# A change to a kernel

A Trainium2 kernel in raw Bass. Each change is traced through the code before it is run; then its result is given, and at the end why.

## The inputs

From the reference program:

~~~python
kernel_name = 'mk_early_fusion_embed_d1_tok_img256_r4_73974f'
~~~

The reference program's inputs, by name, type and shape:

~~~text
x: float32 [64, 64, 64, 3]
x_txt: int32 [64, 77]
L0_tok_fc0_w: float32 [3, 32]
L0_tok_fc0_b: float32 [32]
L0_tok_ln0_g: float32 [32]
L0_tok_ln0_b: float32 [32]
L0_tok_w1r: float32 [4, 32, 32, 12, 12]
L0_tok_w1i: float32 [4, 32, 32, 12, 12]
L0_tok_w2r: float32 [4, 32, 32, 12, 12]
L0_tok_w2i: float32 [4, 32, 32, 12, 12]
L0_tok_conv_w: float32 [4, 32, 32]
L0_tok_conv_b: float32 [4, 32]
L0_tok_ln_g: float32 [4, 32]
L0_tok_ln_b: float32 [4, 32]
L0_tok_fc1_w: float32 [32, 128]
L0_tok_fc1_b: float32 [128]
L0_tok_fc2_w: float32 [128, 64]
L0_tok_fc2_b: float32 [64]
L0_tok_fc3_w: float32 [64, 1]
L0_tok_fc3_b: float32 [1]
L0_txt_token_emb: float32 [8000, 64]
L0_txt_instr_emb: float32 [1024, 64]
L0_txt_arg_emb: float32 [1024, 64]
L0_txt_gamma: float32 [64]
L0_txt_beta: float32 [64]
L0_attn_W_qkv: float32 [192, 64]
L0_attn_W_proj: float32 [64, 64]
L0_attn_b_proj: float32 [64]
L0_attn_temperature: float32 [1]
L0_ffn_route_id: int32 [64]
L0_ffn_Wi: float32 [128, 64]
L0_ffn_bi: float32 [128]
L0_ffn_Wr: float32 [2, 16, 128, 128]
L0_ffn_br: float32 [2, 16, 128]
L0_ffn_Ws: float32 [2, 1, 128, 128]
L0_ffn_bs: float32 [2, 1, 128]
L0_ffn_Wo: float32 [64, 128]
L0_ffn_bo: float32 [64]
~~~

## The kernel

This version passes the check below. Parts that the changes do not touch are left out, as marked.

~~~python
import numpy as np
import concourse.bass as bass
from concourse import mybir
from contextlib import ExitStack
F32 = mybir.dt.float32
I32 = mybir.dt.int32
ALU = mybir.AluOpType
ACT = mybir.ActivationFunctionType
AX = mybir.AxisListType
IMGS, Y, X, C = 64, 64, 64, 32
PAIRS = IMGS // 2
KX, KYH = 12, 12
KY = 2 * KYH
MODES = KYH * KX
LAYERS = 4
CH = C // 2
STEM = 0
COUPLES = PAIRS // 2
TRIG = 2 * KX
EPS = 1e-5
TXT = 77
TOK = Y + TXT
# ... lines 23 to 29 stand in the diff
    eng.wait_ge(sem, value)
def waits_apart(eng, passed):
    eng.sem_inc(passed, 1)
def couple(step, i, per, pairs=2):
    for p in range(pairs):
        for j in range(per):
            step(i, p, j)
def each_step(eng, step, drain, per):
    couple(step, 0, per)
    couple(step, 1, per)
    with eng.Fori(2, COUPLES - 1) as i:
        couple(step, i, per)
    couple(step, COUPLES - 1, per)
    couple(step, COUPLES, per, drain)
def behind(i, p, j, lag, per):
    n, j = divmod(per * p + j - lag, per)
    i, p = i + n // 2, n % 2
    if isinstance(i, int) and not 0 <= i < COUPLES:
        return None
    return i, p, j
def token_network(nc, t, tokens):
    with ExitStack() as ctx:
        def sb(name, shape, dt=F32):
            return ctx.enter_context(nc.sbuf_tensor(name, shape, dt))
        def sem(name):
            return ctx.enter_context(nc.semaphore(name))
        h_dram = nc.dram_tensor("h_scratch", [PAIRS, 128, 16 * 128], F32).ap()
        g_dram = nc.dram_tensor("g_scratch", [IMGS, KY, 2, 2, 6 * CH * 2], F32).ap()
        wsb = sb("wsb", [128, MODES, 2, C])
        xsb = sb("xsb", [128, MODES, IMGS])
        hc = [sb(f"hc{p}", [128, 16, 128]) for p in range(2)]
        ho = [sb(f"ho{h}", [128, 8, 128]) for h in range(2)]
        hp = [sb(f"hp{p}", [128, 2, C, 2, 16]) for p in range(2)]
# ... lines 63 to 68 left out
        var = [sb(f"var{u}", [128, 16]) for u in range(2)]
        rstd = [sb(f"rstd{u}", [128, 16]) for u in range(2)]
# ... lines 71 to 81 stand in the diff
        gbx = sb("gbx", [128, LAYERS, 2, C])
        dyi = sb("dyi", [128, 2, 32])
# ... lines 84 to 88 left out
        cb = sb("cb", [64, LAYERS, C])
# ... lines 90 to 93 left out
        stem_gb = sb("stem_gb", [128, 4])
# ... lines 95 to 104 left out
        tstat = sb("tstat", [128, TH])
        tmhalf = sb("tmhalf", [128, TH])
        PAD = 64
        add = [a1[:, b, 0:PAD + TXT] for b in range(2)]
# ... lines 109 to 115 left out
        ps = ctx.enter_context(nc.psum_tensor("ps", [128, 8, 512], F32))
# ... lines 117 to 129 left out
        passed = sem("passed")
# ... lines 131 to 138 left out
        main_ready = sem("main_ready")
# ... lines 140 to 143 left out
        dc_ready = sem("dc_ready")
        rstd_ready = sem("rstd_ready")
        norm_ready = sem("norm_ready")
# ... lines 147 to 150 left out
        hc_ready = sem("hc_ready")
        a_psr = sem("a_psr")
        a_ready = sem("a_ready")
        x_psr = sem("x_psr")
        x_ready = sem("x_ready")
        z_psr = sem("z_psr")
        zb_ready = [sem(f"zb_ready{c}") for c in range(2)]
        zl_psr = sem("zl_psr")
        zl_ready = sem("zl_ready")
        h_out = [sem(f"h_out{h}") for h in range(2)]
        h_in = [[sem(f"h_in{p}{h}") for h in range(2)] for p in range(2)]
        gt_in = [sem(f"gt_in{p}") for p in range(2)]
        mix_ready = sem("mix_ready")
        gs_part = sem("gs_part")
        gs_ready = sem("gs_ready")
        g_out = [sem(f"g_out{n}") for n in range(ROWBUFS)]
# ... lines 167 to 178 left out
        tnorm = sem("tnorm")
        trstd_ready = sem("trstd_ready")
# ... lines 181 to 187 left out
        TNORM = 16
        NCONST = 16 * len(loads)
        NLATE = 16 * len(late_loads)
        def rank(s, g):
            return s * PAIRS + g
# ... lines 193 to 201 stand in the diff
            return tile[0:64 + 2 * TRIG].rearrange("k e (v c r) -> k c (e v) r", v=2, r=8)[:, c:c + n]
        def hp_unit(b, h, u):
            return hp[b][:, u, :, :, 8 * h:8 * h + 8].rearrange("p c v r -> p (c v) r")
        @block.sync
        def _(sp):
# ... lines 207 to 220 left out
            def load_w(s, i):
                if not (isinstance(i, int) and i == 0 and isinstance(s, int) and s == 0):
                    sp.wait_ge(w_cent, s * COUPLES + i)
                    waits_apart(sp, passed)
                sp.dma_start(wsb[:, bass.ds(i * WCH, WCH)], t["w"][bass.ds(s, 1), :, bass.ds(i * WCH, WCH)]
                             .rearrange("a p m s c -> (a p) m s c")).then_inc(w_in, 16)
            def h_half(g, h):
                return h_dram[bass.ds(g, 1), :, 1024 * h:1024 * h + 1024].rearrange("a p n -> (a p) n")
            def store_h(s, g, h):
# ... lines 230 to 236 stand in the diff
                for c in range(2):
# ... lines 238 to 243 stand in the diff
                    if p == 0 and h == 0:
                        load_w(0, i)
                    if h == 1 and (nxt := behind(i, p, 0, -4, 2)):
                        sp.wait_ge(main_ready, 2 * rank(0, g) + 2)
                        waits_apart(sp, passed)
# ... lines 249 to 303 stand in the diff
                            waits_apart(sp, passed)
# ... lines 305 to 311 stand in the diff
                        waits_apart(sp, passed)
                        for m in range(2):
                            for k in range(2):
                                for u in range(2):
                                    row = 32 * (2 * k + u)
# ... lines 317 to 321 left out
                    if isinstance(i, int) and i == COUPLES - 1 and p == 0 and h == 0:
                        sp.wait_ge(tnorm, TNORM)
# ... lines 324 to 331 stand in the diff
                sp.wait_ge(tok_out[p], 128 * COUPLES)
        @block.tensor
        def _(pe):
# ... lines 335 to 346 left out
            def widen(s, b, g, h):
# ... lines 348 to 359 left out
            def conv(s, b, g, h):
# ... lines 361 to 368 left out
                for r in range(8):
                    for u in range(2):
                        for m in range(2):
                            k = slice(64 * u, 64 * u + 64)
                            last = nc.tensor.matmul(main_ps(s, h, u)[64 * m:64 * m + 64, r:512:8],
                                                    hc[b][k, 8 * h + r, 64 * m:64 * m + 64], cwl[k],
                                                    start=False, stop=True, skip_group_check=True,
                                                    tile_position=(64 * u, 64 * m))
                last.then_inc(main_ready, 1)
            def modes(z, b, k, col):
                for c in range(2):
                    for u in range(2):
                        rows = slice(64 * c, 64 * c + 64)
                        last = nc.tensor.matmul(z[c][64 * u:64 * u + 2 * TRIG, 32 * col:32 * col + 32],
                                                gt[b][rows, :, :, :, k].rearrange("k m x s -> k (m x s)"), dyi[rows, u, :],
                                                start=True, stop=True, tile_position=(64 * c, 64 * u))
                return last
# ... lines 386 to 392 stand in the diff
                if end == 16:
                    last.then_inc(z_psr, 1)
            def i1_last(b, g, h, e):
                if h == 0 and e == 0:
                    pe.wait_ge(gt_ready, rank(LAYERS, g) - PAIRS + 1)
                if isinstance(g, int):
                    at_least(pe, zl_ready, 8 * g + 4 * h + 2 * e)
                waits_apart(pe, passed)
# ... lines 401 to 403 left out
            def turn(s, b, g, h, k):
# ... lines 405 to 422 left out
            def f1(s, b, g, j):
# ... lines 424 to 428 left out
                for k in range(8):
                    for a in range(2):
                        for u in range(2):
                            row = 64 * a + 32 * u
# ... lines 433 to 437 left out
            def f2(s, b, g, m):
# ... lines 439 to 449 left out
            def stem():
                def step(i, p, h):
# ... lines 452 to 458 left out
                    if old:
                        f1(STEM, old[1], 2 * old[0] + old[1], 2 * old[2] + 1)
                    if c := behind(i, p, h, 5, 2):
# ... lines 462 to 520 stand in the diff
                at_least(pe, a2_ready, n)
                pe.wait_ge(zl_ready, batches_before(g, h, k))
# ... lines 523 to 539 left out
            def fc3_rows(g, h):
                pe.wait_ge(a2_ready, 4 * g + 2 * h + 2)
                at_least(pe, hst_ready, 2 * g + h)
                for k in range(2):
                    for u in range(2):
                        row = 32 * (2 * k + u)
# ... lines 546 to 548 left out
            def loaded_last(b, g):
                return 8 * (g - b) + 16 + 16 * (LAYERS - 1) * PAIRS * (1 - b)
            def last_pass(s):
# ... lines 552 to 557 stand in the diff
                        if k == 0 and (d := where(i, p, h, 3)):
                            fc3_rows(*d)
                        if k == 1 and behind(i, p, h, 0, 2):
# ... lines 561 to 566 left out
                        if c:
                            turn_last(*c, k)
# ... lines 569 to 580 stand in the diff
            pe.wait_ge(zl_ready, 8)
            last_pass(LAYERS)
        @block.scalar
        def _(act):
            act.wait_ge(const_in, NCONST)
            act.wait_ge(consts_ready, CONSTS)
            def square(s, g, h, u):
                q = 2 * rank(s, g) + h
                act.wait_ge(main_ready, q + 1)
# ... lines 590 to 596 left out
            def gelu(s, g, h, u):
                if u == 0 and h == 0:
                    act.wait_ge(a_psr, 4 * rank(s, g))
                if u == 0 and h == 1:
                    act.wait_ge(t_ready, 4 * rank(s, g))
                act.wait_ge(zt_ready, 4 * (rank(s, g) - PAIRS) + 2 * h + u + 1)
                nc.scalar.activation(hp_unit(0, h, u), zt[h][:, u].rearrange("p (n r) -> p n r", r=8), ACT.Gelu
                                     ).then_inc(hp_ready, 1)
            def hc_copy(s, g, h, k):
                if k == 0:
                    at_least(act, h_out[h], 16 * rank(s, g))
                act.wait_ge(t_ready, 4 * rank(s, g) + 2 * h + k + 1)
                dst = ho[h][:, 4 * k:4 * k + 4].rearrange("p a n -> p (a n)")
                if s is STEM:
                    nc.scalar.activation(dst, t_mid, ACT.Identity, bias=stem_gb[:, 1:2], scale=stem_gb[:, 0:1]).then_inc(hc_ready, 1)
                else:
                    nc.scalar.copy(dst, t_mid).then_inc(hc_ready, 1)
            def stem_root(g, h):
                act.wait_ge(var_ready, 4 * g + 2 * h + 2)
                nc.scalar.activation(root[h][:], sums[h][:], ACT.Sqrt).then_inc(root_ready, 1)
            def affine(g, h, k):
# ... lines 618 to 624 stand in the diff
            def z_copy(s, g):
                act.wait_ge(z_psr, rank(s, g) - PAIRS + 1)
                nc.scalar.copy(z_part(zb[0], CH, CH), z_mid[1][0:64 + 2 * TRIG].rearrange("k (c e n) -> k c e n", c=CH, e=2)
                               ).then_inc(zb_ready[1], 1)
            def x_copy(s, g):
                act.wait_ge(x_psr, rank(s, g) + 1)
                dst, src = xsb[:, :, bass.ds(2 * g, 2)], x_ps.rearrange("p (m k) -> p k m", m=2)
                if s is STEM:
                    nc.scalar.activation(dst, src, ACT.Copy, scale=stem_gb[:, 2:3]).then_inc(x_ready, 1)
                else:
                    nc.scalar.copy(dst, src).then_inc(x_ready, 1)
            def gt_part1(s, g, c):
                if c == 0:
                    act.wait_ge(gt_in[0], 32 * (rank(s, g) - PAIRS + 1))
                src, dst = gt[0][64 * c:64 * c + KY], gt[0][64 * c + 32:64 * c + 32 + KY]
                nc.scalar.copy(dst[:, :, :, 0, :], src[:, :, :, 1, :])
                last = nc.scalar.mul(dst[:, :, :, 1, :], src[:, :, :, 0, :], -1.0)
                if c == 1:
                    last.then_inc(gt_ready, 1)
            def stem():
                def step(i, p, h):
                    g, t, old = 2 * i + p, where(i, p, h, 2), behind(i, p, h, 3, 2)
                    if behind(i, p, h, 0, 2):
# ... lines 648 to 704 stand in the diff
            def gelu1(g, h, k):
# ... lines 706 to 709 left out
            def gelu2(g, h, k):
                act.wait_ge(f2_psr, 4 * g + 2 * h + k + 1)
                at_least(act, f3_psr, 2 * g + h)
                nc.scalar.activation(a2[k][:], f2_ps, ACT.Gelu, bias=fc2b[:]).then_inc(a2_ready, 1)
            def last_pass(s):
# ... lines 715 to 726 left out
                each_step(act, step, 2, 2)
# ... lines 728 to 739 stand in the diff
            last_pass(LAYERS)
        @block.vector
        def _(dve):
            def text_rows():
                n = 0
                def link(*ins):
# ... lines 746 to 760 left out
                link(v.tensor_tensor(args, pos, top[b][:, PAD:], ALU.subtract))
                for half in range(2):
# ... lines 763 to 782 stand in the diff
            def text_end(n):
                v, wide = nc.vector, [128, TH, 64]
                if n == 0:
                    dve.wait_ge(trstd_ready, 1)
                    v.tensor_tensor(emb[:], emb[:], tstat[:].unsqueeze(2).to_broadcast(wide), ALU.mult).then_inc(tnorm, 1)
                if n == 1:
                    dve.wait_ge(tnorm, TNORM - 2)
                    v.tensor_tensor(emb[:], emb[:], txt_gb[:, 0:1, :].to_broadcast(wide), ALU.mult).then_inc(tnorm, 1)
                if n == 2:
                    dve.wait_ge(tnorm, TNORM - 1)
                    v.tensor_tensor(emb[:], emb[:], txt_gb[:, 1:2, :].to_broadcast(wide), ALU.add).then_inc(tnorm, 1)
# ... lines 794 to 866 left out
            def gain(s, g, h, u):
                z = zt[h][:, u].rearrange("p (c n) -> p c n", c=C)
                dve.wait_ge(norm_ready, 4 * rank(s, g) + 2 * h + u + 1)
                nc.vector.tensor_tensor(z, z, channels(s, 0).unsqueeze(2).to_broadcast([128, C, 16]), ALU.mult
                                        ).then_inc(gain_ready, 1)
            def bias(s, g, h, u):
                z = zt[h][:, u].rearrange("p (c n) -> p c n", c=C)
                dve.wait_ge(gain_ready, 4 * rank(s, g) + 2 * h + u + 1)
                nc.vector.tensor_tensor(z, z, channels(s, 1).unsqueeze(2).to_broadcast([128, C, 16]), ALU.add
                                        ).then_inc(zt_ready, 1)
            def z_copy(s, g):
                dve.wait_ge(z_psr, rank(s, g) - PAIRS + 1)
                nc.vector.tensor_copy(z_part(zb[0], 0, CH), z_mid[0][0:64 + 2 * TRIG].rearrange("k (c e n) -> k c e n", c=CH, e=2)
                                      ).then_inc(zb_ready[0], 1)
# ... lines 881 to 886 left out
            def gt_part1(b, g):
                dve.wait_ge(gt_in[b], 16 * (g - b) + 32 + 32 * (LAYERS - 1) * PAIRS * (1 - b))
                for c in range(2):
                    src, dst = gt[b][64 * c:64 * c + KY], gt[b][64 * c + 32:64 * c + 32 + KY]
                    nc.vector.tensor_copy(dst[:, :, :, 0, :], src[:, :, :, 1, :])
                    last = nc.vector.tensor_scalar(dst[:, :, :, 1, :], src[:, :, :, 0, :], -1.0, None, ALU.mult)
                last.then_inc(gt_ready, 1)
            def w_sum(s, i):
                dve.wait_ge(w_in, 16 * (COUPLES * s + i + 1))
                if not (isinstance(i, int) and i == 0 and s is STEM):
                    dve.wait_ge(w_cent, COUPLES * s + i)
                nc.vector.tensor_reduce(wmean[:], wsb[:, bass.ds(i * WCH, WCH)],
                                        axis=AX.X, op=ALU.add).then_inc(w_mean, 1)
            def stem():
                def step(i, p, h):
# ... lines 902 to 911 left out
                    if p == 0 and h == 1 and here:
                        w_sum(STEM, i)
                for i in range(2):
                    couple(step, i, 2)
# ... lines 916 to 961 stand in the diff
                        out_copy(*d, 1 - p if h else p)
                    if c:
                        normalise(s, *c, 1)
# ... lines 965 to 979 left out
            def out_copy(g, h, b):
                dve.wait_ge(f3_psr, 2 * g + h + 1)
# ... lines 982 to 1011 stand in the diff
                    z_copy_last(0, 0, h, e)
            gt_part1(1, 1)
            last_pass(LAYERS)
        @block.gpsimd
        def _(pool):
# ... lines 1017 to 1020 left out
            def rstds(s, g, h, u):
                pool.wait_ge(var_ready, 4 * rank(s, g) + 2 * h + u + 1)
                nc.gpsimd.tensor_tensor(rstd[u][:], var[u][:], mhalf[:], ALU.pow).then_inc(rstd_ready, 1)
            def w_centre(s, i):
                k = COUPLES * s + i
                chunk = wsb[:, bass.ds(i * WCH, WCH)]
# ... lines 1027 to 1029 left out
                waits_apart(pool, passed)
# ... lines 1031 to 1033 left out
                                        ALU.subtract).then_inc(w_sub, 1)
                pool.wait_ge(w_sub, 2 * k + 2)
# ... lines 1036 to 1049 stand in the diff
                    if i == 1:
# ... lines 1051 to 1058 stand in the diff
                                                       if at.start <= c < at.stop][0]
                    nc.gpsimd.indirect_dma_start(
                        out=dst, out_offset=None, in_=t[("token_emb", "instr_emb", "arg_emb")[k]],
# ... lines 1062 to 1070 stand in the diff
HEADS, HD = 8, 8
HID, EXPERTS = 128, 16
QPAD = 160
assert 3 * BLK == TOK and KEY0[2] + KEYS == TOK
def attention_and_experts(nc, t, tokens, out):
    with ExitStack() as ctx:
        def sb(name, shape, dt=F32):
            return ctx.enter_context(nc.sbuf_tensor(name, shape, dt))
        def sem(name):
            return ctx.enter_context(nc.semaphore(name))
# ... lines 1081 to 1127 left out
        ps = ctx.enter_context(nc.psum_tensor("pst", [128, 8, 512], F32))
# ... lines 1129 to 1622 left out
    out["stem_gb"] = np.stack([np.tile(np.repeat(sg, 2), 2), np.tile(np.repeat(sb_, 2), 2), np.tile(np.repeat(sg, 2), 2),
                               np.concatenate([np.stack([sb_, zero[0:C]], axis=1).reshape(64), zero])], axis=1)
# ... lines 1625 to 1696 left out
~~~

## The check

Each version is built for the chip and then run in the instruction-level simulator with its race detector on. The run must end, and the outputs must be finite and agree with the reference within bounds. A version can fail by a data race, a semaphore race, a deadlock, NaN or inf, wrong values, a read of memory that it has not written, or a refusal by the build. The simulator fills memory that was never written with NaN and refuses most reads of bytes that still belong to an earlier tile.

## Change 1, to the kernel above

~~~diff
--- before.py
+++ after.py
@@ -23,7 +23,7 @@
 TH = (TXT + 1) // 2
 GATHERS = 8
 WCH = MODES // COUPLES
-ROWBUFS = 4
+ROWBUFS = 6
 def at_least(eng, sem, value):
     if isinstance(value, int) and value <= 0:
         return
@@ -71,11 +71,11 @@
         mhalf = sb("mhalf", [128, 16])
         sums, root, inv, step = ([sb(f"{n}{h}", [128, 2, 16]) for h in range(2)] for n in ("sums", "root", "inv", "step"))
         wmean = sb("wmean", [128, WCH, 2])
-        gs = [sb(f"gs{n}", [2 * IMGS, 2, KX // 2, 2, CH]) for n in range(ROWBUFS)]
+        gs = [sb(f"gs{n}", [128, 2, KX // 2, 2, CH]) for n in range(ROWBUFS)]
         xin = [sb(f"xin{p}", [128, 2, 128]) for p in range(2)]
         a1 = sb("a1", [128, 4, 512])
         a2 = [sb(f"a2{k}", [128, 2, 512]) for k in range(2)]
-        hst = [wsb[:, 16 * p:16 * p + 16].rearrange("p m s c -> p (m s c)") for p in range(2)]
+        hst = [hp[p][:].rearrange("p u c v r -> p (u c v r)")[:, 0:1024] for p in range(2)]
         ident = sb("ident", [128, 128])
         d1 = sb("d1", [128, 2, 2 * KX, 2])
         cy = sb("cy", [128, KY])
@@ -193,9 +193,59 @@
         def where(i, p, h, lag):
             c = behind(i, p, h, lag, 2)
             return c and (2 * c[0] + c[1], c[2])
-        def stored(eng, s, r):
-            if r >= ROWBUFS:
-                eng.wait_ge(g_out[r % ROWBUFS], 32 * (KY // ROWBUFS * (s - 1) + r // ROWBUFS))
+        def mix_number(s, half):
+            return 2 * (s - 1) + half
+        def stored(eng, s, half, e):
+            uses = 2 * mix_number(s, half) + e // ROWBUFS
+            at_least(eng, g_out[e % ROWBUFS], 64 * uses)
+        def stored_all(eng, s, half):
+            for n in range(ROWBUFS):
+                eng.wait_ge(g_out[n], 128 * (mix_number(s, half) + 1))
+                waits_apart(eng, passed)
+        def mix_banks(s, half):
+            if isinstance(s, int) and half == 0 and s == 1:
+                return 5, 4, 7
+            if isinstance(s, int) and half == 1 and s == LAYERS:
+                return 2, 3, 4, 5
+            return 4, 5, 6, 7
+        def with_mix(eng, step, drain, mix):
+            couple(step, 0, 2)
+            couple(step, 1, 2)
+            with eng.Fori(2, COUPLES - 1) as i:
+                couple(step, i, 2)
+            couple(step, COUPLES - 1, 2)
+            mix()
+            couple(step, COUPLES, 2, drain)
+        def near(s, g, n):
+            if isinstance(g, int) and not 0 <= g + n < PAIRS:
+                if isinstance(s, int) and (g + n < 0 and s == 1 or g + n >= PAIRS and s == LAYERS - 1):
+                    return None
+                return (s - 1, g + n + PAIRS) if g + n < 0 else (s + 1, g + n - PAIRS)
+            return s, g + n
+        def layer_stream(eng, step, mix):
+            def body(s):
+                with eng.Fori(2, 8) as g:
+                    step(s, g)
+                mix(s, 1)
+                with eng.Fori(8, 14) as g:
+                    step(s, g, g - 8)
+                step(s, 14, 6)
+                with eng.Fori(15, 24) as g:
+                    step(s, g, g - 8)
+                mix(s + 1, 0)
+                with eng.Fori(24, 30) as g:
+                    step(s, g)
+                step(s, 30)
+                step(s, 31)
+            step(1, 0)
+            step(1, 1)
+            with eng.Fori(1, LAYERS - 1) as s:
+                body(s)
+                step(s + 1, 0)
+                step(s + 1, 1)
+            body(LAYERS - 1)
+            step(LAYERS - 1, 32)
+            step(LAYERS - 1, 33)
         def z_part(tile, c, n):
             return tile[0:64 + 2 * TRIG].rearrange("k e (c n) -> k c e n", n=16)[:, c:c + n]
         def z_part_last(tile, c, n):
@@ -230,7 +280,9 @@
                 sp.wait_ge(hc_ready, 4 * rank(s, g) + 2 * h + 2)
                 waits_apart(sp, passed)
                 sp.dma_start(h_half(g, h), ho[h][:].rearrange("p a n -> p (a n)")).then_inc(h_out[h], 16)
-            def load_h(b, g, h):
+            def load_h(b, s, g, h):
+                sp.wait_ge(h_out[h], 16 * (rank(s, g) - PAIRS + 1))
+                waits_apart(sp, passed)
                 sp.dma_start(hc[b][:, 8 * h:8 * h + 8, :].rearrange("p a n -> p (a n)"), h_half(g, h)
                              ).then_inc(h_in[b][h], 16)
             def load_gt(b, g):
@@ -238,6 +290,16 @@
                     sp.dma_start(gt[b][64 * c:64 * c + KY].rearrange("k m x s c -> k m (x s c)"),
                                  g_dram[bass.ds(2 * g, 2), :, c].rearrange("m k b n -> k m (b n)")
                                  ).then_inc(gt_in[b], 16)
+            def mix(s, half):
+                for e in range(KY // 2):
+                    sp.wait_ge(gs_ready, KY // 2 * mix_number(s, half) + e + 1)
+                    waits_apart(sp, passed)
+                    for b in range(2):
+                        for r in range(2):
+                            row = 64 * b + 32 * r
+                            sp.dma_start(g_dram[32 * half:32 * half + 32, 2 * e + r, :, b, :],
+                                         gs[e % ROWBUFS][row:row + 32].rearrange("i g x s c -> i g (x s c)")
+                                         ).then_inc(g_out[e % ROWBUFS], 16)
             def stem_step(i, p, h):
                 g = 2 * i + p
                 if behind(i, p, h, 0, 2):
@@ -249,55 +311,35 @@
                         load_x(nxt[0], nxt[1])
                 if c := where(i, p, h, 2):
                     store_h(0, *c)
-            each_step(sp, stem_step, 1, 2)
-            def between(s, final):
+            with_mix(sp, stem_step, 1, lambda: mix(1, 0))
+            def layer_step(s, g, chunk=None):
+                here, old, older = g < PAIRS if isinstance(g, int) else True, near(s, g, -1), near(s, g, -2)
+                nxt, soon = (near(s, g, 1) or (LAYERS, 0), near(s, g, 2)) if here else (None, None)
+                if here and isinstance(s, int) and s == LAYERS - 1 and isinstance(g, int) and g == 30:
+                    soon = (LAYERS, 0)
+                if chunk is not None:
+                    load_w(s, chunk)
                 for h in range(2):
-                    sp.wait_ge(h_out[h], 16 * PAIRS * s)
-                waits_apart(sp, passed)
-                for b in range(2 if final else 1):
-                    for h in range(2):
-                        load_h(b, b, h)
-                for r in range(KY):
-                    row = (s - 1) * KY + r
-                    sp.wait_ge(gs_ready, row + 1)
-                    waits_apart(sp, passed)
-                    for b in range(2):
-                        sp.dma_start(g_dram[:, r, :, b, :],
-                                     gs[r % ROWBUFS][64 * b:64 * b + IMGS].rearrange("i g x s c -> i g (x s c)")
-                                     ).then_inc(g_out[r % ROWBUFS], 16)
-                for n in range(ROWBUFS):
-                    sp.wait_ge(g_out[n], 32 * (KY // ROWBUFS) * s)
-                    waits_apart(sp, passed)
-                load_gt(0, 0)
-                if final:
-                    load_gt(1, 1)
-                else:
-                    sp.wait_ge(z_psr, (s - 1) * PAIRS + 1)
-                    waits_apart(sp, passed)
-                    load_gt(0, 1)
-            def layer_pass(s):
-                between(s, False)
+                    if here:
+                        sp.wait_ge(main_ready, 2 * rank(s, g) + h + 1)
+                        waits_apart(sp, passed)
+                        load_h(0, *nxt, h)
+                    if h == 0 and older:
+                        store_h(*older, 1)
+                    if h == 0 and old:
+                        store_h(*old, 0)
+                    if h == 1 and soon:
+                        if isinstance(g, int) and g in (14, 30):
+                            stored_all(sp, soon[0], 0 if g == 30 else 1)
+                        sp.wait_ge(z_psr, rank(s, g) + 1 - PAIRS + 1)
+                        waits_apart(sp, passed)
+                        load_gt(0, soon[1])
+            def last_pass(s):
                 def step(i, p, h):
                     g = 2 * i + p
-                    if p == 0 and h == 0 and behind(i, p, h, 0, 2):
-                        load_w(s, i)
-                    if nxt := where(i, p, h, -2):
-                        sp.wait_ge(main_ready, 2 * rank(s, g) + h + 1)
-                        waits_apart(sp, passed)
-                        load_h(0, *nxt)
-                    if h == 1 and behind(i, p, h, 0, 2) and (nxt := where(i, p, 0, -4)):
-                        sp.wait_ge(z_psr, rank(s, g) + 1 - PAIRS + 1)
-                        waits_apart(sp, passed)
-                        load_gt(0, nxt[0])
-                    if h == 0:
-                        for lag in (3, 2):
-                            if c := where(i, p, h, lag):
-                                store_h(s, *c)
-                each_step(sp, step, 2, 2)
-            def last_pass(s):
-                between(s, True)
-                def step(i, p, h):
-                    g = 2 * i + p
+                    if isinstance(i, int) and i == 0 and p == 0 and h == 1:
+                        mix(s, 1)
+                        stored_all(sp, s, 1)
                     if behind(i, p, h, 0, 2) and (nxt := where(i, p, h, -4)):
                         if h == 0:
                             sp.wait_ge(zl_psr, 4 * g + 4)
@@ -305,7 +347,7 @@
                             load_gt(p, nxt[0])
                         sp.wait_ge(main_ready, 2 * rank(s, g) + h + 1)
                         waits_apart(sp, passed)
-                        load_h(p, *nxt)
+                        load_h(p, s, *nxt)
                     if h == 0 and (c := behind(i, p, 1, 4, 2)):
                         n = 2 * c[0] + c[1]
                         sp.wait_ge(hst_ready, 2 * n + 2)
@@ -324,8 +366,17 @@
                         sp.dma_start(tokens[:, Y:Y + TH, :], emb[0:64]).then_inc(txt_out, 16)
                         sp.dma_start(tokens[:, Y + TH:TOK, :], emb[64:128, 0:TXT - TH]).then_inc(txt_out, 16)
                 each_step(sp, step, 2, 2)
-            with sp.Fori(1, LAYERS) as s:
-                layer_pass(s)
+            for h in range(2):
+                load_h(0, 1, 0, h)
+            stored_all(sp, 1, 0)
+            load_gt(0, 0)
+            sp.wait_ge(z_psr, 1)
+            waits_apart(sp, passed)
+            load_gt(0, 1)
+            layer_stream(sp, layer_step, mix)
+            load_gt(1, 1)
+            for h in range(2):
+                load_h(1, LAYERS, 1, h)
             last_pass(LAYERS)
             sp.wait_ge(txt_out, 32)
             for p in range(2):
@@ -386,7 +437,7 @@
             def i1(s, g, first, end):
                 if first == 0:
                     pe.wait_ge(gt_ready, rank(s, g) - PAIRS + 1)
-                    pe.wait_ge(x_ready, PAIRS * s if isinstance(g, int) and g < 3 else rank(s, g) - 2)
+                    pe.wait_ge(x_ready, PAIRS if isinstance(s, int) and s == 1 and isinstance(g, int) and g == 0 else rank(s, g) - 2)
                     waits_apart(pe, passed)
                 for k in range(first, end):
                     last = modes(z_mid, 0, k, k)
@@ -462,59 +513,60 @@
                         f2(STEM, c[1], 2 * c[0] + c[1], c[2])
                     if t:
                         turn(STEM, t[1], 2 * t[0] + t[1], h, 1)
-                each_step(pe, step, 3, 2)
-            def layer(s):
-                def pair(g):
-                    return None if isinstance(g, int) and not 0 <= g < PAIRS else g
-                def step(g):
-                    here, old, older, nxt = pair(g), pair(g - 1), pair(g - 2), pair(g + 1)
-                    if here is not None:
-                        widen(s, 0, here, 0)
-                    if older is not None:
-                        turn(s, 0, older, 1, 0)
-                    if here is not None:
-                        conv(s, 0, here, 0)
-                    if older is not None:
-                        turn(s, 0, older, 1, 1)
-                        f2(s, 0, older, 0)
-                    if old is not None:
-                        turn(s, 0, old, 0, 0)
-                    if older is not None:
-                        f2(s, 0, older, 1)
-                    if old is not None:
-                        turn(s, 0, old, 0, 1)
-                    if here is not None:
-                        widen(s, 0, here, 1)
-                        conv(s, 0, here, 1)
-                    for j, piece in enumerate(((0, 6), (6, 11), (11, 16), None)):
-                        if old is not None:
-                            f1(s, 0, old, j)
-                        if nxt is not None and piece:
-                            i1(s, nxt, *piece)
-                for g in range(3):
-                    step(g)
-                with pe.Fori(3, PAIRS - 1) as g:
-                    step(g)
-                for g in range(PAIRS - 1, PAIRS + 2):
-                    step(g)
-            def mix(s):
-                pe.wait_ge(x_ready, PAIRS * s)
+                def first_mix():
+                    pe.wait_ge(hc_ready, 4 * PAIRS - 4)
+                    pe.wait_ge(a_ready, 4 * PAIRS - 6)
+                    mix(1, 0)
+                with_mix(pe, step, 3, first_mix)
+            def layer_step(s, g, chunk=None):
+                here, nxt = (near(s, g, 0), near(s, g, 1)) if not isinstance(g, int) or g < PAIRS else (None, None)
+                old, older = near(s, g, -1), near(s, g, -2)
+                def of(pair, op, *rest):
+                    if pair:
+                        op(pair[0], 0, pair[1], *rest)
+                of(here, widen, 0)
+                of(older, turn, 1, 0)
+                of(here, conv, 0)
+                of(older, turn, 1, 1)
+                of(older, f2, 0)
+                of(old, turn, 0, 0)
+                of(older, f2, 1)
+                of(old, turn, 0, 1)
+                of(here, widen, 1)
+                of(here, conv, 1)
+                for j, piece in enumerate(((0, 6), (6, 11), (11, 16), None)):
+                    of(old, f1, j)
+                    if nxt and piece:
+                        i1(*nxt, *piece)
+            def layer_mix(s, half):
+                n = rank(s, 8) if half else rank(s - 1, 24)
+                pe.wait_ge(hc_ready, 4 * n - 6)
+                pe.wait_ge(a_ready, 4 * n - 4)
+                for c in range(2):
+                    pe.wait_ge(zb_ready[c], n - PAIRS + 1)
+                pe.wait_ge(x_ready, n - 2)
+                mix(s, half)
+            def mix(s, half):
+                banks, before = mix_banks(s, half), KY // 2 * mix_number(s, half)
+                pe.wait_ge(x_ready, PAIRS * (s - 1) + PAIRS // 2 * (half + 1))
                 pe.wait_ge(w_cent, COUPLES * s)
+                pe.wait_ge(dc_ready, half + 1)
+                images = slice(IMGS // 2 * half, IMGS // 2 * half + IMGS // 2)
+                for e in range(KY // 2):
+                    if e >= len(banks):
+                        pe.wait_ge(gs_ready, before + e - len(banks) + 1)
+                    waits_apart(pe, passed)
+                    for a in range(6):
+                        for r in range(2):
+                            for b in range(2):
+                                k, row, mode = slice(64 * b, 64 * b + 64), 64 * b + 32 * r, KY * a + 2 * e + r
+                                last = nc.tensor.matmul(
+                                    ps[row:row + 32, banks[e % len(banks)], 64 * a:64 * a + 64],
+                                    xsb[k, mode, images], wsb[k, mode].rearrange("k s c -> k (s c)"),
+                                    start=True, stop=True, tile_position=(64 * b, row))
+                    last.then_inc(mix_ready, 1)
+                pe.wait_ge(gs_ready, before + KY // 2)
                 waits_apart(pe, passed)
-                for r in range(KY):
-                    row = (s - 1) * KY + r
-                    if r >= ROWBUFS:
-                        pe.wait_ge(gs_ready, row - ROWBUFS + 1)
-                        waits_apart(pe, passed)
-                    for a in range(6):
-                        for b in range(2):
-                            k = slice(64 * b, 64 * b + 64)
-                            last = nc.tensor.matmul(
-                                ps[64 * b:64 * b + IMGS, r % ROWBUFS, 64 * a:64 * a + 64],
-                                xsb[k, KY * a + r, :], wsb[k, KY * a + r].rearrange("k s c -> k (s c)"),
-                                start=True, stop=True, tile_position=(64 * b, 64 * b))
-                    last.then_inc(mix_ready, 1)
-                pe.wait_ge(gs_ready, KY * s)
             def fc1_rows(g, h, k):
                 n = 4 * g + 2 * h + k
                 pe.wait_ge(hc_ready, 4 * PAIRS * LAYERS + n + 1)
@@ -552,6 +604,11 @@
                 def step(i, p, h):
                     g = 2 * i + p
                     heads, c, nxt = where(i, p, h, 2), where(i, p, h, 1), where(i, p, h, -2)
+                    if isinstance(i, int) and i == 0 and p == 0 and h == 1:
+                        pe.wait_ge(norm_ready, 4 * PAIRS * LAYERS)
+                        pe.wait_ge(hc_ready, 4 * PAIRS * LAYERS)
+                        pe.wait_ge(zb_ready[0], (LAYERS - 1) * PAIRS)
+                        mix(s, 1)
                     for k in range(2):
                         if heads:
                             fc1_rows(*heads, k)
@@ -569,12 +626,9 @@
                 each_step(pe, step, 2, 2)
             stem()
             pe.wait_ge(late_in, NLATE)
-            pe.wait_ge(dc_ready, 1)
-            with pe.Fori(1, LAYERS) as s:
-                mix(s)
-                i1(s, 0, 0, 16)
-                layer(s)
-            mix(LAYERS)
+            i1(1, 0, 0, 16)
+            layer_stream(pe, layer_step, layer_mix)
+            pe.wait_ge(x_ready, PAIRS * LAYERS)
             for h in range(2):
                 for e in range(2):
                     i1_last(0, 0, h, e)
@@ -618,7 +672,7 @@
                 act.wait_ge(t_ready, 4 * rank(LAYERS, g) + 2 * h + k + 1)
                 nc.scalar.activation(ho[h][:, 4 * k:4 * k + 4].rearrange("p a n -> p (a n)"), t_last, ACT.Identity,
                                      bias=lnp[:, 1:2], scale=lnp[:, 0:1]).then_inc(hc_ready, 1)
-            def a_copy(s, b, g, j):
+            def a_copy(s, g, j, b=0):
                 act.wait_ge(a_psr, 4 * rank(s, g) + j + 1)
                 nc.scalar.copy(asb[b][:, :, 8 * j:8 * j + 8, :].rearrange("p x g s -> p g x s"),
                                a_ps.rearrange("p (g x s) -> p g x s", g=8, s=2)).then_inc(a_ready, 1)
@@ -648,57 +702,45 @@
                         square(STEM, g, h, 0)
                         square(STEM, g, h, 1)
                     if old:
-                        a_copy(STEM, old[1], 2 * old[0] + old[1], 2 * old[2])
+                        a_copy(STEM, 2 * old[0] + old[1], 2 * old[2], old[1])
                     if t:
                         hc_copy(STEM, *t, 0)
                     if behind(i, p, h, 0, 2):
                         stem_root(g, h)
                     if old:
-                        a_copy(STEM, old[1], 2 * old[0] + old[1], 2 * old[2] + 1)
+                        a_copy(STEM, 2 * old[0] + old[1], 2 * old[2] + 1, old[1])
                     if (c := where(i, p, h, 5)) and c[1] == 1:
                         x_copy(STEM, c[0])
                     if t:
                         hc_copy(STEM, *t, 1)
                 each_step(act, step, 3, 2)
-            def layer(s):
-                def even(i, p):
-                    here, old, older, nxt = (where(i, p, 0, lag) for lag in (0, 2, 4, -2))
-                    if older:
-                        hc_copy(s, older[0], 1, 0)
-                    if here:
-                        square(s, here[0], 0, 0)
-                    if older:
-                        hc_copy(s, older[0], 1, 1)
-                    if here:
-                        square(s, here[0], 0, 1)
-                    if old:
-                        gelu(s, old[0], 1, 0)
-                        hc_copy(s, old[0], 0, 0)
-                    if here and nxt:
-                        gt_part1(s, nxt[0], 0)
-                    if old:
-                        gelu(s, old[0], 1, 1)
-                        hc_copy(s, old[0], 0, 1)
-                    if older:
-                        x_copy(s, older[0])
-                    if here and nxt:
-                        gt_part1(s, nxt[0], 1)
-                def odd(i, p):
-                    here, old, nxt = (where(i, p, 0, lag) for lag in (0, 2, -2))
-                    if here:
-                        square(s, here[0], 1, 0)
-                        square(s, here[0], 1, 1)
-                    if old:
-                        for j in range(4):
-                            if j == 3 and nxt:
-                                z_copy(s, nxt[0])
-                            a_copy(s, 0, old[0], j)
-                    elif nxt:
-                        z_copy(s, nxt[0])
-                    if here:
-                        gelu(s, here[0], 0, 0)
-                        gelu(s, here[0], 0, 1)
-                each_step(act, lambda i, p, h: odd(i, p) if h else even(i, p), 2, 2)
+            def layer_step(s, g, chunk=None):
+                here, nxt = (near(s, g, 0), near(s, g, 1)) if not isinstance(g, int) or g < PAIRS else (None, None)
+                old, older = near(s, g, -1), near(s, g, -2)
+                def of(pair, op, *rest):
+                    if pair:
+                        op(*pair, *rest)
+                of(older, hc_copy, 1, 0)
+                of(here, square, 0, 0)
+                of(older, hc_copy, 1, 1)
+                of(here, square, 0, 1)
+                of(old, gelu, 1, 0)
+                of(old, hc_copy, 0, 0)
+                of(nxt, gt_part1, 0)
+                of(old, gelu, 1, 1)
+                of(old, hc_copy, 0, 1)
+                of(older, x_copy)
+                of(nxt, gt_part1, 1)
+                of(here, square, 1, 0)
+                of(here, square, 1, 1)
+                if isinstance(g, int) and g == PAIRS - 1 and nxt:
+                    conv_weights(nxt[0])
+                for j in range(4):
+                    if j == 3:
+                        of(nxt, z_copy)
+                    of(old, a_copy, j)
+                of(here, gelu, 0, 0)
+                of(here, gelu, 0, 1)
             def conv_weights(s):
                 act.wait_ge(main_ready, 2 * PAIRS * s)
                 nc.scalar.copy(cwl[:], cw[:, bass.ds(s - 1, 1)].rearrange("p a n -> p (a n)")).then_inc(cw_ready, 1)
@@ -728,12 +770,11 @@
             stem()
             act.sem_inc(hp_ready, 4 * PAIRS)
             act.wait_ge(late_in, NLATE)
-            with act.Fori(1, LAYERS) as s:
-                conv_weights(s)
-                for c in range(2):
-                    gt_part1(s, 0, c)
-                z_copy(s, 0)
-                layer(s)
+            conv_weights(1)
+            for c in range(2):
+                gt_part1(1, 0, c)
+            z_copy(1, 0)
+            layer_stream(act, layer_step, lambda s, half: None)
             conv_weights(LAYERS)
             for h in range(2):
                 act.wait_ge(h_out[h], 16 * PAIRS * LAYERS)
@@ -763,20 +804,24 @@
                     k, r, w = TH * half, slice(64 * half, 64 * half + 64), TH if half == 0 else TXT - TH
                     for m, src in enumerate((state[r, k:k + w], add[b][r, PAD + k:PAD + k + w], args[r, k:k + w])):
                         v.tensor_copy(idx[r, m, 0:w], src).then_inc(idx_ready, 1)
-            def text_norm():
-                v, wide, n = nc.vector, [128, TH, 64], 0
+            def chained(n):
                 def link(*ins):
                     nonlocal n
                     for x in ins:
                         x.then_inc(tnorm, 1)
                     n += len(ins)
                     dve.wait_ge(tnorm, n)
+                return link
+            def text_sum():
+                v, wide, link = nc.vector, [128, TH, 64], chained(0)
                 dve.wait_ge(gathered, 16 * 3 * TH)
                 for rows in (rows1, rows2):
                     link(*[v.tensor_tensor(emb[:, piece], emb[:, piece], tile, ALU.add) for piece, tile in rows])
                 link(v.tensor_reduce(tstat[:], emb[:], axis=AX.X, op=ALU.add))
                 link(v.tensor_scalar(tstat[:], tstat[:], 1.0 / 64, None, ALU.mult))
                 link(v.tensor_tensor(emb[:], emb[:], tstat[:].unsqueeze(2).to_broadcast(wide), ALU.subtract))
+            def text_squares():
+                v, link = nc.vector, chained(TNORM - 8)
                 link(*[v.tensor_tensor(tile, emb[:, piece], emb[:, piece], ALU.mult) for piece, tile in rows1])
                 link(*[v.tensor_reduce(tstat[:, piece], tile, axis=AX.X, op=ALU.add) for piece, tile in rows1])
                 link(v.tensor_scalar(tstat[:], tstat[:], 1.0 / 64, EPS, ALU.mult, ALU.add))
@@ -916,46 +961,43 @@
                 text_rows()
                 with dve.Fori(2, COUPLES) as i:
                     couple(step, i, 2)
+                constant(0)
+                mix(1, 0)
                 couple(step, COUPLES, 2, 3)
-            def layer(s):
-                def even(i, p):
-                    here, old = where(i, p, 0, 0), where(i, p, 0, 1)
-                    if old:
-                        normalise(s, *old, 0)
-                        gain(s, *old, 0)
-                        bias(s, *old, 0)
-                        normalise(s, *old, 1)
-                        gain(s, *old, 1)
-                    if here:
-                        reduce(s, *here, 0)
-                    if old:
-                        bias(s, *old, 1)
-                    if here:
-                        reduce(s, *here, 1)
-                def odd(i, p):
-                    here, old = where(i, p, 1, 0), where(i, p, 1, 1)
-                    if old:
-                        normalise(s, *old, 0)
-                        gain(s, *old, 0)
-                        bias(s, *old, 0)
-                    if here:
-                        reduce(s, *here, 0)
-                    if old:
-                        normalise(s, *old, 1)
-                    if here:
-                        reduce(s, *here, 1)
-                    if old:
-                        gain(s, *old, 1)
-                    if nxt := where(i, p, 0, -2):
-                        z_copy(s, nxt[0])
-                    if old:
-                        bias(s, *old, 1)
-                    if here and p == 0:
-                        w_sum(s, i)
-                each_step(dve, lambda i, p, h: odd(i, p) if h else even(i, p), 2, 2)
+            def constant(half):
+                dve.wait_ge(x_ready, PAIRS // 2 * (half + 1))
+                dc = xsb[:, 0, IMGS // 2 * half:IMGS // 2 * half + IMGS // 2]
+                nc.vector.tensor_scalar(dc, dc, stem_gb[:, 3:4], None, ALU.add).then_inc(dc_ready, 1)
+            def layer_step(s, g, chunk=None):
+                here, nxt = (near(s, g, 0), near(s, g, 1)) if not isinstance(g, int) or g < PAIRS else (None, None)
+                old = near(s, g, -1)
+                def of(pair, op, *rest):
+                    if pair:
+                        op(*pair, *rest)
+                of(old, normalise, 1, 0)
+                of(old, gain, 1, 0)
+                of(old, bias, 1, 0)
+                of(old, normalise, 1, 1)
+                of(old, gain, 1, 1)
+                of(here, reduce, 0, 0)
+                of(old, bias, 1, 1)
+                of(here, reduce, 0, 1)
+                of(here, normalise, 0, 0)
+                of(here, gain, 0, 0)
+                of(here, bias, 0, 0)
+                of(here, reduce, 1, 0)
+                of(here, normalise, 0, 1)
+                of(here, reduce, 1, 1)
+                of(here, gain, 0, 1)
+                of(nxt, z_copy)
+                of(here, bias, 0, 1)
+                if chunk is not None:
+                    w_sum(s, chunk)
             def last_pass(s):
                 def step(i, p, h):
                     c, nxt = where(i, p, h, 1), where(i, p, h, -2)
+                    if isinstance(i, int) and i == 0 and p == 0 and h == 1:
+                        mix(s, 1)
                     if c:
                         normalise(s, *c, 0)
                     if d := where(i, p, h, 3):
@@ -982,30 +1024,29 @@
                 if h == 0:
                     at_least(dve, tok_out[b], 64 * (g - b))
                 nc.vector.tensor_scalar(hst[b][:, 512 * h:512 * h + 512], f3_ps, fc3b[:], None, ALU.add).then_inc(hst_ready, 1)
-            def mix(s):
-                for r in range(KY):
-                    stored(dve, s, r)
-                    dve.wait_ge(mix_ready, (s - 1) * KY + r + 1)
-                    copy = nc.vector.tensor_copy(gs[r % ROWBUFS][:].rearrange("i g a s c -> i g (a s) c"),
-                                                 ps[:, r % ROWBUFS, 0:KX * C].rearrange("i (n g c) -> i g n c", g=2, c=CH))
-                    if r == 0:
+            def mix(s, half):
+                m = mix_number(s, half)
+                for e in range(KY // 2):
+                    stored(dve, s, half, e)
+                    dve.wait_ge(mix_ready, KY // 2 * m + e + 1)
+                    bank = mix_banks(s, half)[e % len(mix_banks(s, half))]
+                    copy = nc.vector.tensor_copy(gs[e % ROWBUFS][:].rearrange("i g a s c -> i g (a s) c"),
+                                                 ps[:, bank, 0:KX * C].rearrange("i (n g c) -> i g n c", g=2, c=CH))
+                    if e == 0:
                         copy.then_inc(gs_part, 1)
-                        dve.wait_ge(gs_part, s)
-                        dc = gs[0][0:IMGS, :, 0, 0, :]
-                        copy = nc.vector.tensor_tensor(dc, dc, cb[:, bass.ds(s - 1, 1), :]
+                        dve.wait_ge(gs_part, m + 1)
+                        dc = gs[0][0:IMGS // 2, :, 0, 0, :]
+                        copy = nc.vector.tensor_tensor(dc, dc, cb[0:IMGS // 2, bass.ds(s - 1, 1), :]
                                                        .rearrange("p a (g c) -> p (a g) c", g=2), ALU.add)
                     copy.then_inc(gs_ready, 1)
             stem()
-            dve.wait_ge(x_ready, PAIRS)
-            nc.vector.tensor_scalar(xsb[:, 0, :], xsb[:, 0, :], stem_gb[:, 3:4], None, ALU.add).then_inc(dc_ready, 1)
+            text_sum()
+            constant(1)
             dve.sem_inc(gain_ready, 4 * PAIRS)
-            text_norm()
             dve.wait_ge(late_in, NLATE)
-            with dve.Fori(1, LAYERS) as s:
-                mix(s)
-                z_copy(s, 0)
-                layer(s)
-            mix(LAYERS)
+            z_copy(1, 0)
+            layer_stream(dve, layer_step, mix)
+            text_squares()
             gt_part1(0, 0)
             for h in range(2):
                 for e in range(2):
@@ -1036,14 +1077,20 @@
                 waits_apart(pool, passed)
                 nc.gpsimd.tensor_tensor(chunk[:, :, 0, :], chunk[:, :, 0, :], sgn[:].unsqueeze(2).to_broadcast([128, WCH, C]),
                                         ALU.mult).then_inc(w_cent, 1)
-            def run_pass(s, final=False):
+            def layer_step(s, g, chunk=None):
+                if isinstance(g, int) and g >= PAIRS:
+                    return
+                for h in range(2):
+                    for u in range(2):
+                        rstds(s, g, h, u)
+                if chunk is not None:
+                    w_centre(s, chunk)
+            def last_pass(s):
                 def step(i, p, h):
-                    if behind(i, p, h, 0, 2):
-                        for u in range(2):
-                            rstds(s, 2 * i + p, h, u)
-                        if p == 0 and h == 1 and not final:
-                            w_centre(s, i)
-                each_step(pool, step, 0, 2)
+                    for u in range(2):
+                        rstds(s, 2 * i + p, h, u)
+                with pool.Fori(0, COUPLES) as i:
+                    couple(step, i, 2)
             def stem():
                 for i in range(COUPLES):
                     w_centre(STEM, i)
@@ -1051,8 +1098,6 @@
                         pool.wait_ge(idx_ready, 6)
                     if i > 0:
                         gather(GATHERS * (i - 1), min(GATHERS, 3 * TH - GATHERS * (i - 1)))
-                pool.wait_ge(tnorm, TNORM - 3)
-                nc.gpsimd.tensor_tensor(tstat[:], tstat[:], tmhalf[:], ALU.pow).then_inc(trstd_ready, 1)
             def gather(first, count):
                 for k, c in [divmod(n, TH) for n in range(first, first + count)]:
                     dst = emb[:, c, :] if k == 0 else [tile[:, c - at.start, :] for at, tile in (rows1, rows2)[k - 1]
@@ -1062,9 +1107,10 @@
                         in_offset=bass.IndirectOffsetOnAxis(ap=idx[:, k, c:c + 1], axis=0)).then_inc(gathered, 16)
             stem()
             pool.sem_inc(rstd_ready, 4 * PAIRS)
-            with pool.Fori(1, LAYERS) as s:
-                run_pass(s)
-            run_pass(LAYERS, final=True)
+            layer_stream(pool, layer_step, lambda s, half: None)
+            pool.wait_ge(tnorm, TNORM - 3)
+            nc.gpsimd.tensor_tensor(tstat[:], tstat[:], tmhalf[:], ALU.pow).then_inc(trstd_ready, 1)
+            last_pass(LAYERS)
 BLK = TOK // 3
 KEYS = 119
 KEY0 = [0, 11, 22]
~~~

### Trace

1. Hunks in order.
- ROWBUFS 4→6; `gs` keeps 128 partitions and gains two tiles; `hst` moves from `wsb` to the first 1024 floats of `hp[p]`.
- Helpers are added or rewritten: `stored`, `stored_all` (`g_out`), `mix_banks`, `with_mix`, `near`, `layer_stream`.
- sync: `load_h` waits on `h_out`; `mix(s, half)` stores to `g_dram`; `layer_step` is new; the last pass carries `mix(4,1)`.
- tensor: the `x_ready` wait in `i1`; the stem's first mix (banks 5,4,7); layer mixes (4..7); the last one (2..5).
- scalar: `a_copy` arguments; `layer_step`, with `conv_weights` at pair 31.
- vector: text split at `tnorm` 8; `constant(half)`; `mix`.
- gpsimd: `layer_step`; the pow moves after the stream.

2. Mix data. KY=24, so e runs 0..11. The matmul writes `ps[row:row+32, bank, 64a:64a+64]`, with row = 64b+32r and mode = 24a+2e+r. Each is K=64, M=32, at tile (64b,row). The two b values are different row tiles; do they share a bank × quadrant? Their outputs are partitions 0-63 and 64-127. The Trainium skill's PSUM page puts the collision at bank × quadrant, so they stay apart. The store sends `gs[row:row+32]` to `g_dram[32*half:..., 2e+r, :, b, :]`, 192 floats on both sides. The constant row (ky 0, b 0) is partitions 0..31 of `gs[0]`, which `gs[0][0:IMGS // 2]` names.

3. `g_out` counts. Each e has four DMAs, 64 in all, and each buffer has two uses per mix. For mix number 0, e=6 waits for 64; number 1, e=0 waits for 128. `stored_all` waits 128*(m+1). Could later increments fill an earlier wait? A buffer's next DMAs need `gs_ready`, which follows vector's own `stored` wait. Closed. `gs_ready` is 12m+e+1 on both sides; `gs_part` is m+1.

4. Stream boundaries. The order is step(1,0), step(1,1), a loop over s=1,2 of body plus step(s+1,0), step(s+1,1), then body(3) and steps 32, 33. Symbolic `near(s+1, 0, -1)` gives (s,31). At s=1, g=0 it gives None. At s=3, `near(3,31,1)` is None. At 32, old is (3,31) and older (3,30). At 33, old is None and older is (3,31). Every pair is drained once. gpsimd returns for g≥32, so `rstds` covers exactly 32 pairs per layer.

5. Weights. Chunks run 0..5, 6, 7..15, which is sixteen. Does `load_w(s,0)` at g=8 overwrite weights still being read? sync has just run `mix(s,1)`, whose last wait is `gs_ready` 12m+12, so all PE reads ended. PE's `mix(s+1,0)` after g=23 waits `w_cent` 16(s+1); the last `w_sum` and `w_centre` are in step 23 and need nothing later. No cycle.

6. `xsb`. `mix(s,0)` reads images 0..31 after `x_ready` 32(s-1)+16. `mix(s,1)` reads 32..63 after 32s, while layer s has rewritten only pairs 0..5. Pair 16's copy needs a PE result issued after that mix, whose final `gs_ready` wait shows its matmuls complete. `constant(0)` waits for 16 and `constant(1)` for 32; PE waits `dc_ready` half+1. Closed.

7. PSUM before the mixes. Before `mix(s,1)`, with n=rank(s,8), step 7 has left turns through (6,h0): 4n-6. f1 reached pair 6: 4n-4. f2 reached pair 5: n-2. The z copies reached pair 8: n-31. These equal the four waits, and each is met by scalar or vector inside step 7. In the stem, half-step 63 gives `hc_copy` index 61, so 124, and `a_copy` index 60, so 122; both equal `first_mix`. Only banks 5,4,7 are used there and x copies are not awaited; the layout of `x_ps` is left out. A bank is reused after `gs_ready` before+e-len+1.

8. Last mix. Scalar, vector and PE finish layer 3 first. PE waits `norm_ready` 512, `hc_ready` 512, `zb_ready[0]` 96 and `x_ready` 128, then uses banks 2..5. sync at (0,0,0) needs `zl_psr` 4 and the first conv, both issued by PE earlier. Vector enters `mix` at the same half-step, before `normalise`. No circular wait appears. Whether `i1_last` output lies in banks 2..5 is left out.

9. `g_dram` and `gt`. `load_gt` for pair 16 is at g=14 behind `stored_all(s,1)`; for the next layer's pair 0, at g=30 behind `stored_all(s+1,0)`. Is an old read still in flight when `mix(s,1)` writes pairs 16..31? Steps 0..7 wait `z_psr` of layer s, which follows every earlier `gt` load. Loads into `gt[0]` by the last pass total 97, so 3104, equal to 16*(0)+32+32*96.

10. `h_dram`. `load_h` waits `h_out[h]` 16*(rank-31); `load_h(0,1,0,h)` waits 16. Could two stores fill that count? `hc_copy` waits `h_out` 16*rank before refilling `ho[h]`, so one store per h is in flight. sync at (3,31) loads (4,0) through `or (LAYERS, 0)`; pair 1 is loaded after the stream.

11. `conv_weights(s+1)` at g=31 waits `main_ready` 64(s+1). PE's conv(31,1) precedes its need for scalar's later copies, and scalar's squares precede the wait. No deadlock.

12. `hst` in `hp`. Does the last pass use `hp`? `gelu` writes `hp_unit(0,...)` in layers only. `normalise(s,*c,u)` and `turn_last(*c,k)` take no buffer argument, unlike `turn(s,b,...)`, which fits tiles `zt[h]`. The bodies are left out, so this is supported, not proved. Earlier `hp` reads end before `hc_ready` 512. Keeping it in `wsb` would have collided with `mix(4,1)`.

13. Text. `text_squares` starts at 8; its end must be 13 for the pow: two pieces, two reductions and one scalar, 8+5. Then `text_sum` is 2+3+3=8 if `rows2` has three tiles. The counts agree with TNORM-3. The squares now write `rows1` tiles after the layers; the tile behind part of `rows1` is left out. If it were `zt`, scalar's last gelu could race; nothing printed shows that. The pow precedes gpsimd's last pass, and vector's squares precede vector's, so they do not block.

14. Space grows by 2*384*4 = 3072 bytes per partition; the total cannot be formed.

15. Counts, ranges and orders close in every printed place. The riskiest new access is PE's mix over banks 4..7 in mid-stream, closed by the `hc_ready` 4n-6, `a_ready`, `zb_ready` and `x_ready` waits. Remaining risk lies in unseen aliases of `hp` and `rows1`. The forecast is a pass.

Verdict before the run: it passes the check (chance of passing: 76 in 100).

### Result

The version passed the check. It also gave the right result on a Trainium2 chip.

## Why change 1 passed

A near version failed with a data race:

~~~text
PsumBankConflict: PSUM bank conflict (core 0): Activation READ(ps) and the earlier PE WRITE(ps) both use PSUM bank 6, partitions 0-31, and nothing orders them: the earlier instruction is PE instruction #36329 and engine Activation is only synchronized with PE instructions through #36320.
Prior Instruction I-12052 :  PE Matmult out=[dt.float32@ps_set+3136:[[4096, 48], [1, 32]]] in=[dt.float32@dyi_set:[[64, 64], [1, 32]], dt.float32@gt0_set+2:[[768, 64], [16, 48]]] start_tensor_calc=True stop_tensor_calc=True tile_size=(64, 64) tile_position=(0, 0) 
[cut]
~~~

From that version to this one:

~~~diff
--- before.py
+++ after.py
@@ -629,4 +629,5 @@
             i1(1, 0, 0, 16)
             layer_stream(pe, layer_step, layer_mix)
+            pe.wait_ge(x_ready, PAIRS * LAYERS)
             for h in range(2):
                 for e in range(2):
~~~

The fragile place is the hand-over from the layer stream to the last pass. At step 33 scalar issues `x_copy` for pair 31 of layer 3, which waits `x_psr` 128 and raises `x_ready` to 128. PE then leaves the stream and issues `i1_last`. The old code ran `mix(LAYERS)` in between, whose `pe.wait_ge(x_ready, PAIRS * s)` with s=4 is 128. The change moves the last half-mix into `last_pass`, after `i1_last`, so its own wait for 128 comes too late. The added `pe.wait_ge(x_ready, PAIRS * LAYERS)` keeps the order.

The near version lacks exactly that line. Its PE write starts at float 3136 = 6*512 + 64 and covers 48 partitions and 32 columns, with `gt0` and `dyi` as operands. That is bank 6 and fits `modes` in `i1_last`. The Activation read is likely the final `x_copy`; the message does not name it, and the binding of `x_ps` is left out. Activation was synchronized with PE only through #36320, before #36329.

The deciding rule is in the message and the Trainium skill's PSUM page: two engines on one bank and quadrant must be ordered. The version passed in the simulator and gave the right result on the chip.

The trace in hindsight. The forecast was right, but no step tested the deciding wait. Step 8 counted `x_ready` 128 only inside the later mix, and left the banks of `i1_last` open; the near run puts at least one of its writes in bank 6.

Step 2's "192 floats on both sides" counts only the inner run: each row of `gs` and of `g_dram` here carries 2*192 = 384 floats, as step 14 uses. Step 7's "x copies are not awaited" is too broad: `mix(1, 0)` waits `x_ready` 16, though not the later stem x copies. Step 12 is false in "would have collided with `mix(4,1)`": vector's mix at half-step 1 waits `mix_ready` 96 before the first `out_copy` at half-step 3. Step 15's "close in every printed place" skips the wait before `i1_last`.

Steps 12 and 13 rested on left-out aliases of `hp` and `rows1`; the pass shows no fault there. Step 14's space doubt is settled by the build.

To carry over. When a block that also carried a wait is moved past other PSUM writes, check that the wait stays ahead of the first write that follows the old place, here `x_ready` 128 before `i1_last`.
